# A change to a kernel

A Trainium2 kernel in raw Bass. Each change is traced through the code before it is run; then its result is given, and at the end why.

## The inputs

The reference program's inputs, by name, type and shape:

~~~text
x: float32 [6250, 256]
src: int32 [200000]
dst: int32 [200000]
edge_weight: float32 [200000]
L0_gnn_ln6_g: float32 [256]
L0_gnn_ln6_b: float32 [256]
L0_gnn_W6: float32 [256, 256]
L0_gnn_b6: float32 [256]
L0_gnn_ln7_g: float32 [256]
L0_gnn_ln7_b: float32 [256]
L0_gnn_W7: float32 [256, 256]
L0_gnn_b7: float32 [256]
L0_gnn_Wp: float32 [256, 256]
L0_gnn_bp: float32 [256]
L0_mix_Wq: float32 [256, 256]
L0_mix_Wk: float32 [256, 256]
L0_mix_Wv: float32 [256, 256]
L0_mix_Wm: float32 [256, 256]
L0_mix_W1: float32 [512, 512]
L0_mix_W2: float32 [512, 256]
L0_mix_g1: float32 [256]
L0_mix_b1: float32 [256]
L0_mix_g2: float32 [256]
L0_mix_b2: float32 [256]
L0_ffn_Wg: float32 [256, 8]
L0_ffn_bg: float32 [8]
L0_ffn_W1: float32 [8, 256, 512]
L0_ffn_b1: float32 [8, 512]
L0_ffn_W2: float32 [8, 512, 256]
L0_ffn_b2: float32 [8, 256]
~~~

## The kernel

This version passes the check below. Parts that the changes do not touch are left out, as marked.

~~~python
from contextlib import ExitStack
import numpy as np
import concourse.bass as bass
from concourse import mybir
ALU = mybir.AluOpType
ACT = mybir.ActivationFunctionType
AX = mybir.AxisListType
F32 = mybir.dt.float32
I32 = mybir.dt.int32
BF16 = mybir.dt.bfloat16
F16 = mybir.dt.float16
P = 128
N_NODES, N_EDGES, D = 6250, 200000, 256
KB = D // P
W = -(-N_NODES // P)
NCH = -(-N_EDGES // P)
# ... lines 17 to 25 left out
PACK = 4
FRONT = 8
NCOL = -(-(NCH + 1) // 8) * 8
# ... lines 29 to 31 left out
DCOL = NCOL + FRONT
EDGE_LINKS = 6
HEADS, HD = 8, 32
HPB = P // HD
NE, HID = 8, 512
HBLK = HID // P
EW_COLS = NE * (KB * HID + HBLK * D)
EW_STEP = -(-EW_COLS // W // 8) * 8
Z_UP, W_UP, H_UP = 1024.0, 1024.0, 256.0
HALVES = ((0, 0), (0, 1), (1, 0))
EPS = 1e-5
ATT_EPS = 1e-6
Q, QN = 4, P // 4
PARTS = 3
# ... lines 46 to 58 stand in the diff
ROOT_LINKS = 6 + 3 * NEWTON
assert (W - 1) % TURN == 0 and TURN % 2 == 0 and W % XG == 0 and Q * W <= 256 and DEG % PACK == 0 and PACK * QN == P
class Chain:
    def __init__(self, eng, sem, before, per, turn):
        self.eng, self.sem, self.before, self.per, self.turn, self.n = eng, sem, before, per, turn, 0
    def link(self, ins):
        self.n += 1
        ins.then_inc(self.sem, 1)
        self.eng.wait_ge(self.sem, self.turn * self.per + (self.before + self.n))
def gps_kernel(nc, x, src_cols, dst_cols, ew_cols, dst_rows, vecs, W6T, W7T, WpT, Wq, Wk, Wv, Wm, W1, W2,
               ln_cols, mix_cols, Wg, bg, eW, eb1, eb2, out):
    with ExitStack() as ctx:
        def sb(name, shape, dt=F32):
            return ctx.enter_context(nc.sbuf_tensor(name, shape, dt))
# ... lines 73 to 87 left out
        ident = sb("ident", [P, P])
        ones_row = sb("ones_row", [1, P])
        zero_tile = sb("zero_tile", [P, D])
# ... lines 91 to 99 left out
        dst_f = dst_all[:, FRONT:DCOL]
        ew = sb("ew", [P, NCOL])
        w6 = sb("w6", [P, KB, D]); w7 = sb("w7", [P, KB, D]); wp = sb("wp", [P, KB, D])
        wq = sb("wq", [P, KB, D]); wk = sb("wk", [P, KB, D]); wv = sb("wv", [P, KB, D]); wm = sb("wm", [P, KB, D])
        w1 = sb("w1", [P, 2 * KB, HID]); w2 = sb("w2", [P, HBLK, D])
        lncol = sb("lncol", [P, 4, KB])
        mixcol = sb("mixcol", [P, 2, KB])
        vec = sb("vec", [P, 6, D])
        hb = sb("hb", [1, 2, D])
        w1bias = sb("w1bias", [P, HBLK])
# ... lines 110 to 118 left out
        st_all = sb("st_all", [P, W, 6]); mean_all = sb("mean_all", [P, W]); var_all = sb("var_all", [P, W])
        deg_w = sb("deg_w", [P, W])
        rstd_all = sb("rstd_all", [P, W]); shift_all = sb("shift_all", [P, W]); rstd2_all = sb("rstd2_all", [P, W])
        two = [sb(f"two{i}", [P, 2 * W]) for i in range(4)]
        w_s1 = sb("w_s1", [P, W]); w_s2 = sb("w_s2", [P, W]); w_s3 = sb("w_s3", [P, W])
        dis = sb("dis", [P, W + 1])
# ... lines 125 to 135 left out
        u1 = sb("u1", [P, D]); u2 = sb("u2", [P, D]); u3 = sb("u3", [P, D]); u4 = sb("u4", [P, D]); u5 = sb("u5", [P, D])
# ... lines 137 to 143 left out
        bank = [ctx.enter_context(nc.psum_tensor(f"bank{i}", [P, 512], F32)) for i in range(8)]
# ... lines 145 to 149 left out
        def wide(b):
            return bank[b][:, 0:D]
# ... lines 152 to 154 left out
        flat_ss = ss[:, :, :].rearrange("p a b -> p (a b)")
        touch = [flat_ss[:, i * W * RB:(i + 1) * W * RB].rearrange("p (w b) -> p w b", w=W) for i in range(3)]
        assert 3 * W * RB <= S_SLOTS * P
        dst_i = dst_f[:, :].bitcast(I32)
        xh = experts[:, 0:W * D].rearrange("p (t d) -> p t d", t=W)
        class Carve:
            def __init__(self, flat, at, end):
                self.flat, self.at, self.end = flat, at, end
            def take(self, n, dt=F32):
                words = n if dt == F32 else -(-n // 2)
                piece = self.flat[:, self.at:self.at + words]
                self.at += words
                assert self.at <= self.end
                return piece if dt == F32 else piece.bitcast(dt)
        ffn_room = Carve(w1[:, :, :].rearrange("p k n -> p (k n)"), 0, 2 * KB * HID)
        hT = [hT0]
        hT_part = [[ffn_room.take(HBLK * P, F16).rearrange("p (j n) -> p j n", j=HBLK) for _ in range(2)] for _ in range(2)]
# ... lines 172 to 178 stand in the diff
        dst_qn = room.take(2 * DCOL, BF16).rearrange("p (a c) -> p a c", a=2)
        dst_q, dst_n = dst_qn[:, 0, :], dst_qn[:, 1, :]
        own_r = room.take(1); deg_x = room.take(W)
        iota_nc = room.take(P, BF16).rearrange("p (n c) -> p n c", n=QN)
        fold = room.take(Q * P).rearrange("p (q m) -> p q m", q=Q)
        pick = room.take(PACK)
        deg_m = room.take(W * Q).rearrange("p (t q) -> p t q", q=Q)
        zero_b, ohr, ew_r = room.take(P, BF16), room.take(P, BF16), room.take(PARTS, BF16)[:, 0:PARTS]
        rg = room.take(16 * W)[0:1, :].rearrange("p (a w) -> p a w", w=W)
        early = Carve(flat_gs, room.at, room.end)
# ... lines 189 to 200 stand in the diff
            return bank[4 * b][:, PARTS * Q * PACK:PARTS * Q * PACK + PARTS]
        block = ctx.enter_context(nc.Block())
        def expert_of(w, k):
            return (w, k + LATE) if k < NE - LATE else (w + 1, k - (NE - LATE))
# ... lines 205 to 218 left out
        def degree_table(eng, w):
            return lookup(eng, T_DN, w, 1, NCOL), lookup(eng, T_DBASE, w, 0, W * NCOL)
        @block.sync
        def _(sp):
            sp.dma_start(drow_i, dst_rows).then_inc(s["rows_in"], 16)
            for dst_t, src_t in ((dst_i, dst_cols), (ew[:, :], ew_cols), (src_row[:, :], src_cols)):
                sp.dma_start(dst_t, src_t).then_inc(s["edges_in"], 16)
            for i in range(0, W, XG):
                sp.dma_start(xh[:, i:i + XG, :],
# ... lines 228 to 250 stand in the diff
                sp.dma_start(rows(table, b), zero_tile[:, :]).then_inc(s["blank_out"], 16)
            def tile(t, b):
                r0 = sp.snap(t * P) if not isinstance(t, int) else t * P
                sp.wait_ge(s["xn_done"], t + 1)
                sp.dma_start(xn_d[bass.ds(r0, P), :], t_b[b][:, :]).then_inc(s[f"xn_out{b}"], 16)
            def h1_rows(g):
                sp.dma_start(h1_d[(g * XG + 1) * P:((g + 1) * XG + 1) * P, :].rearrange("(t p) d -> p t d", p=P),
                             xh[:, g * XG:(g + 1) * XG, :]).then_inc(s["h1_out"], 16)
            tile(0, 0)
            with sp.Fori(0, CUTS[2] // 2) as p:
                tile(2 * p + 1, 1)
                tile(2 * p + 2, 0)
            for g in range(2):
                sp.wait_ge(s["h_act"], (g + 1) * XG)
                h1_rows(g)
            with sp.Fori(CUTS[2] // 2, (W - 1) // 2) as p:
                tile(2 * p + 1, 1)
                tile(2 * p + 2, 0)
# ... lines 269 to 276 stand in the diff
            sp.wait_ge(s["kv_acc"], W)
            sp.wait_ge(s["h1_out"], 16 * (W // XG + 1))
            for b in range(2):
                sp.wait_ge(s[f"xn_out{b}"], 16 * ((W + 1 - b) // 2))
            sp.sem_inc(s["table1"], 1)
            sp.dma_start(hself[:, :], rows(h1_d, 1)).then_inc(s["self_in"], 16)
            sp.dma_start(u1[:, :], rows(xn_d, 0)).then_inc(s["xn_in"], 16)
            def window1(w, last=False):
# ... lines 285 to 303 left out
                if last:
                    sp.wait_ge(s["h2_out"], 16 * (W + 1))
                    sp.sem_inc(s["table2"], 1)
# ... lines 307 to 341 left out
        def _(pool):
# ... lines 343 to 379 left out
                                     base=HD - 1, pattern=[[HD, HPB]], channel_multiplier=-1))
            assert n == N_CONSTS
            pc = Chain(pool, s["pool_links"], 0, 0, 0)
            own_q, own_n = dst_q[:, FRONT:DCOL], dst_n[:, FRONT:DCOL]
# ... lines 384 to 397 stand in the diff
                after, off = degree_columns(pool, t)
                with pool.Fori(after - 1, lo + (OWN - DEG + FRONT), 1) as c:
                    pool.wait_ge(s["deg_rest_set"], c + off + 1)
                    pool.tensor_tensor(own_r, dst_all[:, bass.ds(c, 1)], win_first[:, bass.ds(t, 1)],
                                       ALU.subtract).then_inc(s["rest_own"], 1)
# ... lines 403 to 405 left out
                    pool.sem_inc(s["gate"], 1)
# ... lines 407 to 412 left out
            def gathers(layer, table):
                pool.wait_ge(s[f"table{layer + 1}"], 1)
                def chunks(w, some):
                    g = layer * W + w
                    for n in some:
# ... lines 418 to 423 left out
                        pool.indirect_dma_start(
                            gs[:, n, :], None, table[:, :],
                            bass.IndirectOffsetOnAxis(ap=idx_all[:, w, n:n + 1], axis=0),
                            element_offset=P * D).then_inc(s[f"main_in{n}"], 16)
                def rest(n_rest, base):
                    with pool.Fori(0, n_rest, 1) as i:
                        pool.wait_ge(s["idx_rest_set"], base + i + 1)
                        pool.sem_inc(s["gate"], 1)
                        pool.indirect_dma_start(
                            gr[:, :], None, table[:, :],
                            bass.IndirectOffsetOnAxis(ap=idx_r[:, 0:1], axis=0), element_offset=P * D).then_inc(s["rest_in"], 16)
# ... lines 435 to 444 left out
        def _(act):
            act.wait_ge(s["consts"], N_CONSTS)
            def xn_tile(t, b, p):
# ... lines 448 to 450 left out
                act.activation(t_b[b][:, :], xh[:, bass.ds(t, 1), :], ACT.Identity, scale=rstd_all[:, bass.ds(t, 1)],
                               bias=shift_all[:, bass.ds(t, 1)]).then_inc(s["xn_done"], 1)
            def turned(t):
                act.wait_ge(s["xn_tp"], t + 1)
                act.wait_ge(s["h_ps"], t)
                act.copy(xT[:, :, :], half(1)).then_inc(s["xT_set"], 1)
            def key_exp(t):
                act.wait_ge(s["k_ps"], t + 1)
                act.activation(u2[:, :], wide(3), ACT.Relu, scale=-1.0).then_inc(s["k_exp"], 1)
                act.wait_ge(s["k_exp"], 2 * t + 1)
                act.wait_ge(s["k_done"], t)
                act.activation(u3[:, :], u2[:, :], ACT.Exp, scale=-1.0).then_inc(s["k_exp"], 1)
            def scaled(t):
                act.activation(xh[:, bass.ds(t, 1), :], xh[:, bass.ds(t, 1), :], ACT.Copy,
                               scale=dis[:, bass.ds(t + 1, 1)]).then_inc(s["h_act"], 1)
            def degrees_out(i):
                act.wait_ge(s["deg_fold"], i + 1)
                act.copy(deg_w[:, CUTS[i]:CUTS[i + 1]], bank[2][:, 0:CUTS[i + 1] - CUTS[i]]).then_inc(s["deg_out"], 1)
            def pair(p, scale=None, out=None, part=1):
                for b in (0, 1):
                    t = 2 * p + b
                    key_exp(t)
                    if scale is not None:
                        act.wait_ge(s["dis_set"], part)
                        scaled(scale + 2 * b)
# ... lines 476 to 479 left out
                        xn_tile(t + 2, b, p + 1)
                    elif t + 2 < W:
                        act.wait_ge(s["kv_acc"], t + 1)
# ... lines 483 to 506 stand in the diff
            pair(first, out=0)
            pair(first + 1)
            with act.Fori(first + 2, second) as p:
                pair(p, scale=4 * p - 4 * (first + 2))
            n = 4 * (second - first - 2)
            pair(second, scale=n, out=1)
# ... lines 513 to 521 stand in the diff
            def next_h(w):
                act.wait_ge(s["z1_tp"], w + 1)
                act.wait_ge(s["h7_ps"], w)
                act.copy(zT[:, :, :], half(1)).then_inc(s["z1T_set"], 1)
            def next_h_scaled(w):
                act.wait_ge(s["h7_ps"], w + 1)
                act.wait_ge(s["h2_out"], 16 * w)
                act.activation(u4[:, :], wide(7), ACT.Copy, scale=dis[:, bass.ds(w, 1)]).then_inc(s["h2_done"], 1)
            with act.Fori(0, W) as w:
                act.wait_ge(s["xn1_tp"], w + 1)
                act.wait_ge(s["hh_ps"], w)
                act.copy(xT[:, :, :], half(5)).then_inc(s["xn1T_set"], 1)
# ... lines 534 to 536 left out
                act.copy(xn_keep[:, :], u1[:, :]).then_inc(s["xn_kept"], 1)
                act.wait_ge(s["experts_in"], 16 * (w + 1))
                act.activation(ew_part[0][:, bass.ds(w * EW_STEP, EW_STEP)], ew_in[:, :], ACT.Copy,
                               scale=W_UP).then_inc(s["ew_high"], 1)
# ... lines 541 to 543 left out
                act.copy(mT[:, :, :], half(5)).then_inc(s["msgT_set"], 1)
                next_h_scaled(w)
                act.wait_ge(s["mn_tp"], w + 1)
                act.copy(nT[:, :, :], half(5)).then_inc(s["mnT_set"], 1)
                act.wait_ge(s["hh_ps"], w + 1)
                act.wait_ge(s["y1_ps"], w)
                for j in range(HBLK):
                    act.activation(hT[0][:, j, :], bank[6][:, j * P:(j + 1) * P], ACT.Relu,
                                   bias=w1bias[:, j:j + 1]).then_inc(s["hr_done"], 1)
# ... lines 553 to 555 left out
            act.sem_inc(s["gelu_done"], HBLK * LATE)
            act.sem_inc(s["h_high"], LATE)
            def window2(w, epilogue=True):
                if epilogue:
                    act.wait_ge(s["x2_tp"], w + 1)
                    act.wait_ge(s["p_ps"], w)
                    act.copy(xT[:, :, :], half(1)).then_inc(s["x2T_set"], 1)
                for k in range(NE if epilogue else NE - LATE):
                    f, e = expert_of(w, k)
                    if epilogue and k == 3:
                        act.wait_ge(s["z3_tp"], w + 1)
                        act.wait_ge(s["zc_set"], w + 1)
                        act.copy(zT[:, :, :], half(1)).then_inc(s["zn_set"], 1)
                    if epilogue and k == 5:
                        act.wait_ge(s["mt_ps"], w + 1)
                        act.wait_ge(s["b2_ps"], w)
                        act.copy(maskT[:, :], bank[3][0:NE, P // 2:P // 2 + P]).then_inc(s["maskT_set"], 1)
                    act.wait_ge(s["hid_ps"], NE * f + e + 1)
                    if epilogue and k == NE - LATE - 1:
                        act.wait_ge(s["zn_set"], w + 1)
                        act.activation(nT_part[0][:, :, :], zT[:, :, :], ACT.Copy, scale=Z_UP).then_inc(s["zc_high"], 1)
                    act.wait_ge(s["y_ps"], NE * f + e + 1)
                    for j in range(HBLK):
                        act.activation(hid[e % 2][:, j, :], hid[e % 2][:, j, :], ACT.Gelu,
                                       scale=1.0 / (Z_UP * W_UP), bias=eb1c[:, e, j:j + 1]).then_inc(s["gelu_done"], 1)
                    act.wait_ge(s["gelu_done"], HBLK * (NE * f + e + 1))
                    act.activation(hT_part[e % 2][0][:, :, :], hid[e % 2], ACT.Copy,
                                   scale=H_UP).then_inc(s["h_high"], 1)
# ... lines 584 to 587 left out
        def inv_sqrt(dve, ch, v, minus_half, y, t):
            dve.tensor_scalar(minus_half, v, -0.5, None, ALU.mult)
            ch.link(dve.tensor_scalar(y.bitcast(I32), v.bitcast(I32), 1, None, ALU.arith_shift_right))
            ch.link(dve.tensor_scalar(y.bitcast(I32), y.bitcast(I32), -1.0, float(RSQRT_BITS), ALU.mult, ALU.add))
            for _ in range(NEWTON):
                ch.link(dve.tensor_tensor(t, y, y, ALU.mult))
                ch.link(dve.tensor_tensor(t, t, minus_half, ALU.mult))
                ch.link(dve.scalar_tensor_tensor(out=y, in0=t, scalar=1.5, in1=y, op0=ALU.add, op1=ALU.mult))
        def layer_norm(dve, ch, *tiles):
            n = len(tiles)
            for i, (xin, _) in enumerate(tiles):
                last = dve.bn_stats(st[:, 6 * i:6 * i + 6], xin)
            ch.link(last)
            dve.sem_inc(s["gate"], 1)
            for i in range(n):
                last = dve.bn_aggr(mv[:, 2 * i:2 * i + 2], st[:, 6 * i:6 * i + 6])
            ch.link(last)
            var, minus_half, rs, tmp = (rstd[:, i * n:(i + 1) * n] for i in range(4))
# ... lines 606 to 610 left out
        def _(dve):
# ... lines 612 to 625 left out
            dve.tensor_reduce(range_part[:, W:2 * W], touch[2], AX.X, ALU.max).then_inc(s["prep_set"], 1)
            ch.link(dve.tensor_scalar(touch[0], touch[0], float(NCH), None, ALU.mult))
            ch.link(dve.tensor_tensor(touch[0], touch[0], touch[1], ALU.subtract))
            dve.tensor_reduce(range_part[:, 0:W], touch[0], AX.X, ALU.max).then_inc(s["prep_set"], 1)
            dve.tensor_reduce(pick, ident[:, :].rearrange("p (n c) -> p c n", c=PACK), AX.X, ALU.add)
            for q in range(Q):
# ... lines 632 to 677 stand in the diff
            ch.link(dve.scalar_tensor_tensor(out=eq, in0=prev, scalar=float(LO_MIN + OWN - 1), in1=eq, op0=ALU.is_ge,
                                             op1=ALU.mult))
            ch.link(dve.scalar_tensor_tensor(out=shared, in0=gap, scalar=2.0, in1=eq, op0=ALU.is_ge, op1=ALU.mult))
            ch.link(dve.tensor_tensor(n_deg, lo, first, ALU.subtract))
            ch.link(dve.tensor_tensor(n_all, n_deg, shared, ALU.subtract))
            ch.link(dve.tensor_scalar(n_all, n_all, 1.0, None, ALU.max))
            ch.link(dve.tensor_scalar(n_deg, n_deg, float(OWN - DEG), 1.0, ALU.add, ALU.max))
# ... lines 685 to 704 left out
            dve.tensor_scalar(tab[:, T_SHARED, 0:W], spare, float(NO_EDGES), None, ALU.add).then_inc(t_set, 1)
            ch.link(dve.tensor_tensor(gap, lo, n_all, ALU.subtract))
            dve.tensor_scalar(tab[:, T_REST, 0:W], gap, 1.0, None, ALU.add).then_inc(t_set, 1)
            ch.link(dve.scalar_tensor_tensor(out=gap, in0=base, scalar=float(REST_FROM), in1=gap, op0=ALU.add,
                                             op1=ALU.subtract))
            dve.tensor_copy(tab[:, T_OFF, 0:W], gap).then_inc(t_set, 1)
            dve.tensor_scalar(tab[:, T_OFF2, 0:W], gap, total, None, ALU.add).then_inc(t_set, 1)
            ch.link(dve.scalar_tensor_tensor(out=spare2, in0=lo, scalar=float(OWN - DEG + FRONT), in1=n_deg, op0=ALU.add,
                                             op1=ALU.subtract))
# ... lines 714 to 719 stand in the diff
                if not isinstance(t, int) or t:
                    dve.wait_ge(s["deg_ps"], t - 1)
                dve.tensor_tensor(oh_q, dst_q[:, cols].unsqueeze(1).to_broadcast([P, Q, DEG]),
                                  iota_qb[:, bass.ds(t * Q, Q)].unsqueeze(2).to_broadcast([P, Q, DEG]),
                                  ALU.is_equal).then_inc(s["dve_deg"], 1)
            def degrees_weighted(t, b, lo, following=None):
                cols = bass.ds(lo + (OWN - DEG + FRONT), DEG)
                own_n = dst_n[:, cols].rearrange("p (g c) -> p g c", c=PACK)
# ... lines 728 to 739 left out
            def degrees_own(t, b):
# ... lines 741 to 743 left out
                dve.tensor_reduce(deg_x[:, bass.ds(t, 1)], rest_bank(b), AX.X, ALU.add).then_inc(s["deg_read"], 1)
            def degrees_sum(t, b):
                dve.wait_ge(s["deg_read"], t + 1)
                dve.tensor_reduce(deg_m[:, bass.ds(t, 1), :].rearrange("p t q -> p (t q)"),
                                  deg_own[b].rearrange("p (a q) c -> p q a c", q=Q), AX.XY, ALU.add).then_inc(s["deg_sum"], 1)
# ... lines 749 to 753 left out
            def key_sum(t):
                dve.wait_ge(s["k_done"], t + 1)
                dve.wait_ge(s["k_summed"], t + 1)
                dve.scalar_tensor_tensor(out=k_sum[:, :], in0=u1[:, :], scalar=valid[:, bass.ds(t, 1)], in1=k_sum[:, :],
                                         op0=ALU.mult, op1=ALU.add).then_inc(s["k_summed"], 1)
            def rows_h(t):
                dve.wait_ge(s["h_ps"], t + 1)
                dve.scalar_tensor_tensor(out=xh[:, bass.ds(t, 1), :].rearrange("p a b -> p (a b)"), in0=wide(7),
                                         scalar=rstd2_all[:, bass.ds(t, 1)], in1=u8[:, :], op0=ALU.mult,
                                         op1=ALU.add).then_inc(s["h_set"], 1)
            dve.wait_ge(s["weights_set"], 2)
# ... lines 765 to 771 left out
            def root_steps(i):
                v, minus_half, y, w = (a[:, CUTS[i]:CUTS[i + 1]] for a in (deg_w, w_s2, w_s1, w_s3))
                one = dis[:, 1 + CUTS[i]:1 + CUTS[i + 1]]
# ... lines 775 to 781 left out
                dve.tensor_scalar(one, v, 0.0, None, ALU.is_gt).then_inc(links, 1)
                yield
                dve.wait_ge(links, n + 2)
                dve.tensor_scalar(v, v, float(np.finfo(np.float32).tiny), None, ALU.max).then_inc(links, 1)
                yield
                dve.wait_ge(links, n + 3)
                dve.tensor_scalar(minus_half, v, -0.5, None, ALU.mult).then_inc(links, 1)
                yield
                dve.tensor_scalar(y.bitcast(I32), v.bitcast(I32), 1, None, ALU.arith_shift_right).then_inc(links, 1)
# ... lines 791 to 795 left out
                for k in range(NEWTON):
# ... lines 797 to 800 left out
                    dve.tensor_tensor(w, w, minus_half, ALU.mult).then_inc(links, 1)
# ... lines 802 to 806 left out
                dve.tensor_tensor(one, one, y, ALU.mult).then_inc(s["dis_set"], 1)
# ... lines 808 to 833 left out
            first, second = -(-CUTS[1] // TURN), -(-CUTS[2] // TURN)
            assert TURN * first <= CUTS[1] + 2 and TURN * second <= CUTS[2] + 2
            with dve.Fori(0, first) as p:
                tiles(p)
            tiles(first, 0)
            with dve.Fori(first + 1, second) as p:
                tiles(p)
# ... lines 841 to 846 stand in the diff
            ch.link(dve.scalar_tensor_tensor(out=deg, in0=deg, scalar=1.0, in1=deg_x[:, last_w], op0=ALU.add, op1=ALU.add))
            ch.link(dve.tensor_scalar(dis[:, 1 + CUTS[2]:], deg, 0.0, None, ALU.is_gt))
            ch.link(dve.tensor_scalar(deg, deg, float(np.finfo(np.float32).tiny), None, ALU.max))
            inv_sqrt(dve, ch, deg, mh, y, tmp)
# ... lines 851 to 861 stand in the diff
            for k in range(KB):
                dve.tensor_tensor(kvx[:, k, 0:P].rearrange("p (h d) -> p h d", h=HPB),
                                  half(3)[:, k, :].rearrange("p (h d) -> p h d", h=HPB),
                                  headmask[:, :].unsqueeze(2).to_broadcast([P, HPB, HD]), ALU.mult)
                last = dve.tensor_scalar(kvx[:, k, P:P + HPB], headmask[:, :], key_total[:, k:k + 1], None, ALU.mult)
            last.then_inc(s["kvx_set"], 1)
# ... lines 868 to 898 left out
            def window1(w, last=False):
# ... lines 900 to 902 left out
                for k in range(PIECES):
# ... lines 904 to 914 left out
                    if k == 0:
                        dve.wait_ge(s["q_ps"], w + 1)
                        dve.tensor_scalar(t_a[0][:, :], wide(2), 0.0, None, ALU.min).then_inc(s["q_min"], 1)
# ... lines 918 to 933 left out
                    if k == 4:
                        dve.wait_ge(s["m_ps"], w + 1)
                        layer_norm(dve, tc, (wide(4), u7[:, :]))[0].then_inc(s["mn_done"], 1)
# ... lines 937 to 941 left out
                    if k == 5:
                        piece = bass.ds(w * EW_STEP, EW_STEP)
                        dve.wait_ge(s["ew_high"], w + 1)
                        dve.scalar_tensor_tensor(out=ew_part[1][:, piece], in0=ew_in[:, :], scalar=W_UP,
                                                 in1=ew_part[0][:, piece], op0=ALU.mult,
                                                 op1=ALU.subtract).then_inc(s["ew_low"], 1)
# ... lines 948 to 990 left out
            dve.sem_inc(s["zc_set"], 1)
            dve.sem_inc(s["h_low"], LATE)
            dve.sem_inc(s["facc"], LATE + 1)
# ... lines 994 to 998 left out
            def hidden_low(w, e):
                dve.wait_ge(s["h_high"], NE * w + e + 1)
                dve.scalar_tensor_tensor(out=hT_part[e % 2][1][:, :, :], in0=hid[e % 2], scalar=H_UP,
                                         in1=hT_part[e % 2][0][:, :, :], op0=ALU.mult,
                                         op1=ALU.subtract).then_inc(s["h_low"], 1)
            def window2(w, msgs=True, epilogue=True):
# ... lines 1005 to 1008 left out
                for k in range(PIECES if epilogue else NE - LATE):
                    if k == NE - LATE:
                        dve.wait_ge(s["zc_high"], w + 1)
                        dve.scalar_tensor_tensor(out=nT_part[1][:, :, :], in0=zT[:, :, :], scalar=Z_UP,
                                                 in1=nT_part[0][:, :, :], op0=ALU.mult, op1=ALU.subtract).then_inc(s["zc_set"], 1)
# ... lines 1014 to 1037 left out
                    if epilogue and k == 1:
                        dve.wait_ge(s["p_ps"], w + 1)
                        dve.wait_ge(s["r_in"], 16 * (w + 1))
                        dve.tensor_tensor(u4[:, :], wide(4), u2[:, :], ALU.add).then_inc(s["x3_done"], 1)
# ... lines 1042 to 1055 left out
                    if k == NE - LATE + 2:
# ... lines 1057 to 1060 left out
                        dve.tensor_tensor(u8[:, :], wide(4), u4[:, :], ALU.add).then_inc(s["facc"], 1)
# ... lines 1062 to 1086 left out
        def _(pe):
            pe.sem_inc(s["main_used"], S_SLOTS)
            pe.sem_inc(s["rest_used"], REST_FROM + 1)
            pe.sem_inc(s["rest_set"], REST_FROM)
            pe.sem_inc(s["deg_rest_used"], REST_FROM + 1)
# ... lines 1092 to 1118 stand in the diff
                m.then_inc(done, 1)
            def by_rows(b, xt, wt, done, bias=None):
                if bias is not None:
                    mm(wide(b), ones_row[:, :], bias, True, False)
                for k in range(KB):
                    m = mm(wide(b), xt[:, k, :], wt[:, k, :], bias is None and k == 0, k == KB - 1)
# ... lines 1125 to 1138 left out
            def degrees_rest(b, n, base):
# ... lines 1140 to 1143 left out
                mm(bank[4 * b][0:1, D:D + 1], zero_b[:, 0:1], zero_b[:, 0:1], True, True).then_inc(s["deg_ps"], 1)
            def degrees_fold(i):
                pe.wait_ge(s["prep_set"], 2 + Q)
                pe.wait_ge(s["deg_sum"], CUTS[i + 1])
# ... lines 1148 to 1152 left out
            def tile(t):
                pe.wait_ge(s["xT_set"], t + 1)
                by_rows(3, xT, wk, s["k_ps"])
                pe.wait_ge(s["h_set"], t)
# ... lines 1157 to 1180 left out
            with pe.Fori(0, CUTS[1] // 2) as p:
                pair(p)
            pair(CUTS[1] // 2, 0)
            with pe.Fori(CUTS[1] // 2 + 1, CUTS[2] // 2) as p:
                pair(p)
            pair(CUTS[2] // 2, 1)
# ... lines 1187 to 1193 stand in the diff
            pe.wait_ge(s["kxT_set"], KB)
            for k in range(KB):
                for i in range(KB):
                    m = mm(half(3)[:, k, :], (u5, u6)[i][:, k * P:(k + 1) * P], wv[:, i, k * P:(k + 1) * P], i == 0, i == KB - 1)
# ... lines 1198 to 1205 left out
            def rest_messages(n, base):
                with pe.Fori(0, n, 1) as i:
                    pe.wait_ge(s["rest_set"], base + i + (REST_FROM + 1))
                    pe.wait_ge(s["rest_in"], (base + i) * 16 + 16)
                    mm(acc, sr[:, :], gr[:, :], False, True, skip_group_check=True).then_inc(s["rest_used"], 1)
# ... lines 1211 to 1227 left out
            def window1(w, last=False):
# ... lines 1229 to 1231 left out
                mm(acc, ident[:, :], hself[:, :], True, True).then_inc(s["self_used"], 1)
                for k in range(PIECES):
# ... lines 1234 to 1263 left out
                    if k == 6:
                        pe.wait_ge(s["mnT_set"], w + 1)
                        pe.wait_ge(s["hr_done"], HBLK * w)
# ... lines 1267 to 1273 left out
                    if k == 7:
# ... lines 1275 to 1280 left out
                        pe.wait_ge(s["hr_done"], HBLK * (w + 1))
# ... lines 1282 to 1289 left out
            pe.sem_inc(s["y_ps"], 2 + LATE)
            pe.sem_inc(s["hid_ps"], LATE)
# ... lines 1292 to 1311 left out
            def window2(w, msgs=True, epilogue=True):
# ... lines 1313 to 1316 left out
                for k in range(slots):
# ... lines 1318 to 1336 left out
                    if epilogue and k == 5:
                        pe.wait_ge(s["mask_done"], w + 1)
                        pe.transpose(bank[3][0:NE, P // 2:P // 2 + P], mask_n[:, :], ident[:, :]).then_inc(s["mt_ps"], 1)
                    if epilogue and k == 6:
                        pe.wait_ge(s["maskT_set"], w + 1)
                        pe.wait_ge(s["x3_done"], w + 1)
                        mm(wide(4), maskT[:, :], eb2r[:, :], True, True).then_inc(s["b2_ps"], 1)
# ... lines 1344 to 1356 left out
def kernel(**inputs):
# ... lines 1358 to 1361 left out
    def columns(e, **kw):
# ... lines 1363 to 1392 left out
~~~

## The check

Each version is built for the chip and then run in the instruction-level simulator with its race detector on. The run must end, and the outputs must be finite and agree with the reference within bounds. A version can fail by a data race, a semaphore race, a deadlock, NaN or inf, wrong values, a read of memory that it has not written, or a refusal by the build. The simulator fills memory that was never written with NaN and refuses most reads of bytes that still belong to an earlier tile.

## Change 1, to the kernel above

~~~diff
--- before.py
+++ after.py
@@ -46,13 +46,13 @@
 XG = 7
 X_FIRST = 3
 CUTS = (0, 4 * XG, 6 * XG, W)
-H_DVE = CUTS[2]
+H_DVE = CUTS[2] - XG
+H_BOTH = CUTS[2] + 4
 RSQRT_BITS = 0x5F3759DF
 NEWTON = 3
 LN_LINKS = 5 + 3 * NEWTON
 L1_LINKS = 2 * LN_LINKS + 6
-FIRST_LOADS = 4
-WEIGHT_LOADS = 16
+WEIGHT_LOADS = 20
 LATE = NE // 2
 N_CONSTS = 25
 TURN = 6
@@ -172,7 +172,7 @@
         nT_part = [ffn_room.take(KB * P, F16).rearrange("p (k n) -> p k n", k=KB) for _ in range(2)]
         tail = Carve(experts, W * D, W * EW_STEP)
         ew_parts = tail.take(DCOL * PARTS, BF16).rearrange("p (a c) -> p a c", a=PARTS)
-        range_part, range_top = tail.take(2 * W), tail.take(1)
+        range_part, range_all = tail.take(2 * W), tail.take(2 * W)
         cmin, cmax = tail.take(RB), tail.take(RB)
         room = Carve(flat_gs, 0, (SLOTS - 1) * D)
         wide_s = room.take(NCOL)
@@ -189,12 +189,11 @@
         drow_flat = early.take(RB * P)
         drow_i = drow_flat.bitcast(I32).rearrange("p (b e) -> p b e", b=RB)
         drow_f = drow_flat.rearrange("p (b e) -> p b e", b=RB)
-        ints_q, ints_n = (v[:, 0:NCOL].bitcast(I32) for v in (flat_ss, drow_flat))
+        ints_q, ints_n = (v[:, 0:NCOL].bitcast(I32) for v in (wide_s, drow_flat))
         oh_node = [room.take(QN * DEG, BF16).rearrange("p (g n c) -> p g n c", n=QN, c=PACK) for _ in range(2)]
         oh_q = room.take(Q * DEG, BF16).rearrange("p (q c) -> p q c", q=Q)
         oh_w = [room.take(PARTS * Q * DEG, BF16).rearrange("p (a q c) -> p a q c", a=PARTS, q=Q) for _ in range(2)]
         deg_own = [room.take(PARTS * Q * PACK).rearrange("p (a c) -> p a c", c=PACK) for _ in range(2)]
-        range_t, range_row = bank[4][0:2 * W, 0:P], bank[4][0:1, 2 * P:2 * P + 2 * W]
         def deg_bank(b):
             return bank[4 * b][:, 0:PARTS * Q * PACK]
         def rest_bank(b):
@@ -228,23 +227,20 @@
                              x[i * P:(i + XG) * P, :].rearrange("(t p) d -> p t d", p=P)
                              ).then_inc(s["x_first" if i < X_FIRST * XG else "x_in"], 16)
             n = 0
-            for t, a in ((w6, W6T), (w7, W7T), (wk, Wk)):
-                sp.dma_start(t[:, :, :], a.rearrange("(k p) n -> p k n", p=P)).then_inc(s["weights_first"], 16)
-            with nc.allow_non_contiguous_dma(reason="a few columns"):
-                sp.dma_start(lncol[:, :, :], ln_cols).then_inc(s["weights_first"], 16)
-            for t, a in ((wp, WpT), (wq, Wq), (wv, Wv), (wm, Wm), (w1, W1), (w2, W2)):
+            for t, a in ((w6, W6T), (w7, W7T), (wp, WpT), (wq, Wq), (wk, Wk), (wv, Wv), (wm, Wm), (w1, W1), (w2, W2)):
                 sp.dma_start(t[:, :, :], a.rearrange("(k p) n -> p k n", p=P)).then_inc(s["weights_in"], 16)
                 n += 1
             for i in range(5):
                 sp.dma_start(vec[:, i, :], vecs[i:i + 1, :].to_broadcast([P, D])).then_inc(s["weights_in"], 16)
                 n += 1
             with nc.allow_non_contiguous_dma(reason="a few columns"):
+                sp.dma_start(lncol[:, :, :], ln_cols).then_inc(s["weights_in"], 16)
                 sp.dma_start(mixcol[:, :, :], mix_cols).then_inc(s["weights_in"], 16)
                 sp.dma_start(wg[:, :, :], Wg.rearrange("(k p) n -> p k n", p=P)).then_inc(s["weights_in"], 16)
                 sp.dma_start(bgr[:, :], bg.to_broadcast([P, NE])).then_inc(s["weights_in"], 16)
                 sp.dma_start(eb1c[:, :, :], eb1).then_inc(s["weights_in"], 16)
                 sp.dma_start(eb2r[:, :], eb2).then_inc(s["weights_in"], 16)
-                n += 5
+                n += 6
             assert n == WEIGHT_LOADS
             sp.wait_ge(s["consts"], N_CONSTS)
             for table, b in ((xn_d, W), (h1_d, 0), (h1_d, W + 1), (h2_d, W + 1), (x1_d, W), (r_d, 0)):
@@ -269,8 +265,11 @@
             for g in range(2, H_DVE // XG):
                 sp.wait_ge(s["h_act"], (g + 1) * XG)
                 h1_rows(g)
-            for t, n in ((H_DVE, 4), (H_DVE + 4, XG - 4)):
-                sp.wait_ge(s["h_dve"], t + n - H_DVE)
+            for t, n in ((H_DVE, XG), (CUTS[2], H_BOTH - CUTS[2]), (H_BOTH, W - H_BOTH)):
+                if t < H_BOTH:
+                    sp.wait_ge(s["h_dve"], t + n - H_DVE)
+                else:
+                    sp.wait_ge(s["h_act"], H_DVE + n)
                 sp.dma_start(h1_d[(t + 1) * P:(t + n + 1) * P, :].rearrange("(t p) d -> p t d", p=P),
                              xh[:, t:t + n, :]).then_inc(s["h1_out"], 16)
             sp.wait_ge(s["blank_out"], 16 * 6)
@@ -384,14 +383,16 @@
             part = [ew_parts[:, a, FRONT:DCOL] for a in range(PARTS)]
             pool.wait_ge(s["edges_in"], 16 * 3)
             pc.link(pool.tensor_copy(part[0], ew[:, :]))
+            pool.wait_ge(s["prep_set"], 2)
+            pool.partition_all_reduce(range_all, range_part, P, bass.bass_isa.ReduceOp.max).then_inc(s["range_max"], 1)
+            pool.wait_ge(s["prep_set"], 2 + Q + 2)
+            pool.tensor_copy(own_q, ints_q)
+            pool.tensor_copy(own_n, ints_n)
+            pc.link(pool.tensor_copy(dst_f[:, :], dst_i))
             pc.link(pool.tensor_tensor(wide_s, ew[:, :], part[0], ALU.subtract))
             pc.link(pool.tensor_copy(part[1], wide_s))
             pc.link(pool.tensor_tensor(wide_s, wide_s, part[1], ALU.subtract))
             pc.link(pool.tensor_copy(part[2], wide_s))
-            pool.wait_ge(s["prep_set"], 2 + Q + 2)
-            pool.tensor_copy(own_q, ints_q)
-            pool.tensor_copy(own_n, ints_n)
-            pc.link(pool.tensor_copy(dst_f[:, :], dst_i))
             assert pc.n == EDGE_LINKS
             def degrees_rest(t):
                 lo = own_column(pool, t)
@@ -483,24 +484,21 @@
                         xn_tile(t + 2, b, p + 1)
                     if scale is not None:
                         scaled(scale + 2 * b + 1)
-            act.wait_ge(s["shift_ps"], 2)
+            act.wait_ge(s["shift_ps"], 3)
             act.copy(hb[:, 0, :], bank[1][0:1, 0:D])
             act.copy(hb[:, 1, :], bank[2][0:1, 0:D])
+            act.copy(w1bias[:, :], bank[3][:, 0:HBLK])
             for k in range(KB):
                 act.activation(w6[:, k, :], w6[:, k, :], ACT.Copy, scale=lncol[:, 0, k:k + 1])
-                a = act.activation(w7[:, k, :], w7[:, k, :], ACT.Copy, scale=lncol[:, 2, k:k + 1])
+                act.activation(w7[:, k, :], w7[:, k, :], ACT.Copy, scale=lncol[:, 2, k:k + 1])
+                a = act.activation(w1[:, KB + k, :], w1[:, KB + k, :], ACT.Copy, scale=mixcol[:, 0, k:k + 1])
             a.then_inc(s["weights_set"], 1)
-            act.wait_ge(s["shift_ps"], 3)
+            act.wait_ge(s["shift_ps"], 4)
             act.copy(u8[:, :], wide(2)).then_inc(s["weights_set"], 1)
             act.wait_ge(s["stats_set"], 1)
             xn_tile(0, 0, 0)
             xn_tile(1, 1, 0)
-            act.wait_ge(s["shift_ps"], 4)
-            act.copy(w1bias[:, :], bank[3][:, 0:HBLK])
             turned(0)
-            for k in range(KB):
-                a = act.activation(w1[:, KB + k, :], w1[:, KB + k, :], ACT.Copy, scale=mixcol[:, 0, k:k + 1])
-            a.then_inc(s["weights_set"], 1)
             first, second = CUTS[1] // 2, CUTS[2] // 2
             with act.Fori(0, first) as p:
                 pair(p)
@@ -513,9 +511,13 @@
             pair(second + 1, scale=n + 4)
             assert n + 8 == CUTS[1]
             pair(second + 2, scale=n + 8, part=2)
+            for t in range(n + 12, H_DVE):
+                scaled(t)
             degrees_out(2)
             key_exp(W - 1)
-            with act.Fori(n + 12, H_DVE) as t:
+            act.wait_ge(s["dis_set"], len(CUTS) - 1)
+            act.wait_ge(s["h_set"], W)
+            for t in range(H_BOTH, W):
                 scaled(t)
             act.wait_ge(s["kv_acc"], W)
             act.copy(u6[:, :], wide(6)).then_inc(s["kxT_set"], 1)
@@ -632,46 +634,20 @@
                 dve.tensor_reduce(fold[:, q, q * QN:(q + 1) * QN], ident[:, :].rearrange("p (n c) -> p n c", c=PACK), AX.X,
                                   ALU.add).then_inc(s["prep_set"], 1)
             dve.wait_ge(s["edges_in"], 16 * 3)
-            dve.wait_ge(s["prep_set"], 2)
             dve.tensor_scalar(ints_q, dst_i, QN.bit_length() - 1, None, ALU.arith_shift_right).then_inc(s["prep_set"], 1)
             dve.tensor_scalar(ints_n, dst_i, QN - 1, None, ALU.bitwise_and).then_inc(s["prep_set"], 1)
-            dve.wait_ge(s["range_max"], 1)
-            dve.tensor_reduce(range_top[0:2 * W, :], range_t, AX.X, ALU.max).then_inc(s["range_top"], 1)
             for g in range(W // XG):
                 dve.wait_ge(s["x_first" if g < X_FIRST else "x_in"], 16 * (X_FIRST if g < X_FIRST else W // XG - X_FIRST))
                 for t in range(g * XG, (g + 1) * XG):
                     dve.bn_stats(st_all[:, t, :], xh[:, t, :]).then_inc(s["bn_all"], 1)
-            dve.wait_ge(s["bn_all"], W)
-            def stat(i):
-                return st_all[:, :, i]
-            dve.tensor_tensor(w_s1[:, :], stat(1), stat(4), ALU.subtract)
-            dve.tensor_tensor(w_s2[:, :], stat(2), stat(5), ALU.add)
-            ch.link(dve.tensor_tensor(mean_all[:, :], stat(1), stat(4), ALU.add))
-            dve.tensor_scalar(mean_all[:, :], mean_all[:, :], 0.5, None, ALU.mult)
-            ch.link(dve.scalar_tensor_tensor(out=w_s1[:, :], in0=w_s1[:, :], scalar=0.25, in1=w_s1[:, :], op0=ALU.mult,
-                                             op1=ALU.mult))
-            ch.link(dve.scalar_tensor_tensor(out=var_all[:, :], in0=w_s2[:, :], scalar=1.0 / D, in1=w_s1[:, :],
-                                             op0=ALU.mult, op1=ALU.add))
-            both, minus_half, root, tmp = (v[:, :] for v in two)
-            one, onto = slice(0, W), slice(W, 2 * W)
-            ch.link(dve.tensor_scalar(both[:, one], var_all[:, :], EPS, None, ALU.add))
-            ch.link(dve.scalar_tensor_tensor(out=both[:, onto], in0=both[:, one], scalar=EPS, in1=var_all[:, :],
-                                             op0=ALU.mult, op1=ALU.add))
-            inv_sqrt(dve, ch, both, minus_half, root, tmp)
-            dve.tensor_copy(rstd_all[:, :], root[:, one])
-            dve.scalar_tensor_tensor(out=shift_all[:, :], in0=mean_all[:, :], scalar=-1.0, in1=root[:, one], op0=ALU.mult,
-                                     op1=ALU.mult)
-            ch.link(dve.tensor_tensor(rstd2_all[:, :], root[:, one], root[:, onto], ALU.mult))
-            ch.link(dve.tensor_tensor(rstd2_all[:, :], rstd2_all[:, :], both[:, one], ALU.mult))
-            dve.sem_inc(s["stats_set"], 1)
-            dve.wait_ge(s["range_max"], 2)
+            dve.wait_ge(s["range_max"], 1)
             def row(i):
                 return rg[:, i, :]
             first, last, prev, lo, eq, gap, shared, n_all, n_deg = (row(i) for i in range(9))
-            ch.link(dve.tensor_scalar(first, range_row[:, 0:W], -1.0, float(NCH), ALU.mult, ALU.add))
-            dve.tensor_scalar(last, range_row[:, W:2 * W], -1.0, None, ALU.add)
+            ch.link(dve.tensor_scalar(first, range_all[0:1, 0:W], -1.0, float(NCH), ALU.mult, ALU.add))
+            dve.tensor_scalar(last, range_all[0:1, W:2 * W], -1.0, None, ALU.add)
             dve.memset(rg[:, 2, 0:1], -1.0)
-            ch.link(dve.tensor_scalar(rg[:, 2, 1:W], range_row[:, W:2 * W - 1], -1.0, None, ALU.add))
+            ch.link(dve.tensor_scalar(rg[:, 2, 1:W], range_all[0:1, W:2 * W - 1], -1.0, None, ALU.add))
             ch.link(dve.tensor_scalar(lo, last, float(1 - OWN), float(LO_MIN), ALU.add, ALU.max))
             dve.tensor_tensor(eq, first, prev, ALU.is_equal)
             ch.link(dve.tensor_tensor(gap, lo, prev, ALU.subtract))
@@ -714,6 +690,29 @@
             dve.tensor_scalar(tab[:, T_DREST, 0:W], spare2, 1.0, None, ALU.add).then_inc(t_set, 1)
             dve.scalar_tensor_tensor(out=tab[:, T_DOFF, 0:W], in0=base_deg, scalar=float(REST_FROM), in1=spare2,
                                      op0=ALU.add, op1=ALU.subtract).then_inc(t_set, 1)
+            dve.wait_ge(s["bn_all"], W)
+            def stat(i):
+                return st_all[:, :, i]
+            dve.tensor_tensor(w_s1[:, :], stat(1), stat(4), ALU.subtract)
+            dve.tensor_tensor(w_s2[:, :], stat(2), stat(5), ALU.add)
+            ch.link(dve.tensor_tensor(mean_all[:, :], stat(1), stat(4), ALU.add))
+            dve.tensor_scalar(mean_all[:, :], mean_all[:, :], 0.5, None, ALU.mult)
+            ch.link(dve.scalar_tensor_tensor(out=w_s1[:, :], in0=w_s1[:, :], scalar=0.25, in1=w_s1[:, :], op0=ALU.mult,
+                                             op1=ALU.mult))
+            ch.link(dve.scalar_tensor_tensor(out=var_all[:, :], in0=w_s2[:, :], scalar=1.0 / D, in1=w_s1[:, :],
+                                             op0=ALU.mult, op1=ALU.add))
+            both, minus_half, root, tmp = (v[:, :] for v in two)
+            one, onto = slice(0, W), slice(W, 2 * W)
+            ch.link(dve.tensor_scalar(both[:, one], var_all[:, :], EPS, None, ALU.add))
+            ch.link(dve.scalar_tensor_tensor(out=both[:, onto], in0=both[:, one], scalar=EPS, in1=var_all[:, :],
+                                             op0=ALU.mult, op1=ALU.add))
+            inv_sqrt(dve, ch, both, minus_half, root, tmp)
+            dve.tensor_copy(rstd_all[:, :], root[:, one])
+            dve.scalar_tensor_tensor(out=shift_all[:, :], in0=mean_all[:, :], scalar=-1.0, in1=root[:, one], op0=ALU.mult,
+                                     op1=ALU.mult)
+            ch.link(dve.tensor_tensor(rstd2_all[:, :], root[:, one], root[:, onto], ALU.mult))
+            ch.link(dve.tensor_tensor(rstd2_all[:, :], rstd2_all[:, :], both[:, one], ALU.mult))
+            dve.sem_inc(s["stats_set"], 1)
             dve.wait_ge(s["tab_set"], TABLES)
             def degrees_quarter(t, lo):
                 cols = bass.ds(lo + (OWN - DEG + FRONT), DEG)
@@ -841,6 +840,10 @@
             tiles(second, 1)
             assert TURN * (second + 1) == W - 1
             degrees_sum(W - 1, 0)
+            dve.wait_ge(s["dis_set"], 2)
+            dve.wait_ge(s["h_set"], CUTS[2])
+            for t in range(H_DVE, CUTS[2]):
+                dve.tensor_scalar(xh[:, t, :], xh[:, t, :], dis[:, t + 1:t + 2], None, ALU.mult).then_inc(s["h_dve"], 1)
             last_w = slice(CUTS[2], W)
             dve.wait_ge(s["deg_out"], len(CUTS) - 1)
             deg, y, mh, tmp = (v[:, last_w] for v in (deg_w, w_s1, w_s2, w_s3))
@@ -851,11 +854,11 @@
             dve.tensor_tensor(dis[:, 1 + CUTS[2]:], dis[:, 1 + CUTS[2]:], y, ALU.mult).then_inc(s["dis_set"], 1)
             keys(W - 1)
             rows_h(W - 1)
-            key_sum(W - 1)
             dve.wait_ge(s["dis_set"], len(CUTS) - 1)
             dve.wait_ge(s["h_set"], W)
-            for t in range(H_DVE, W):
+            for t in range(CUTS[2], H_BOTH):
                 dve.tensor_scalar(xh[:, t, :], xh[:, t, :], dis[:, t + 1:t + 2], None, ALU.mult).then_inc(s["h_dve"], 1)
+            key_sum(W - 1)
             dve.wait_ge(s["kv_acc"], W)
             dve.tensor_copy(u5[:, :], wide(5)).then_inc(s["kxT_set"], 1)
             dve.wait_ge(s["deg_fold"], len(CUTS))
@@ -1092,27 +1095,22 @@
             pe.sem_inc(s["deg_rest_set"], REST_FROM + 1)
             pe.sem_inc(s["rest_own"], REST_FROM)
             pe.wait_ge(s["consts"], N_CONSTS)
+            pe.wait_ge(s["weights_in"], 16 * WEIGHT_LOADS)
             def mm(out_ap, lhsT, rhs, first, last, **kw):
                 return pe.matmul(out_ap, lhsT, rhs, start=first, stop=last, **kw)
-            pe.wait_ge(s["prep_set"], 2)
-            pe.transpose(range_t, range_part, ident[:, :]).then_inc(s["range_max"], 1)
-            pe.wait_ge(s["range_top"], 1)
-            pe.transpose(range_row, range_top[0:2 * W, :], ident[0:2 * W, 0:2 * W]).then_inc(s["range_max"], 1)
-            pe.wait_ge(s["weights_first"], 16 * FIRST_LOADS)
             for i, wt in enumerate((w6, w7)):
                 for k in range(KB):
                     m = mm(bank[1 + i][0:1, 0:D], lncol[:, 2 * i + 1, k:k + 1], wt[:, k, :], k == 0, k == KB - 1)
                 m.then_inc(s["shift_ps"], 1)
-            for k in range(KB):
-                mm(wide(5 + k), zero_tile[:, 0:P], zero_tile[:, :], True, True)
-            pe.wait_ge(s["weights_set"], 1)
-            mm(wide(2), ones_row[:, :], hb[:, 0, :], True, True).then_inc(s["shift_ps"], 1)
-            pe.wait_ge(s["weights_in"], 16 * WEIGHT_LOADS)
             for j in range(HBLK):
                 for k in range(KB):
                     m = mm(bank[3][:, j:j + 1], w1[:, KB + k, j * P:(j + 1) * P], mixcol[:, 1, k:k + 1], k == 0,
                            k == KB - 1)
             m.then_inc(s["shift_ps"], 1)
+            for k in range(KB):
+                mm(wide(5 + k), zero_tile[:, 0:P], zero_tile[:, :], True, True)
+            pe.wait_ge(s["weights_set"], 1)
+            mm(wide(2), ones_row[:, :], hb[:, 0, :], True, True).then_inc(s["shift_ps"], 1)
             def flip(b, src, done):
                 for k in range(KB):
                     m = pe.transpose(half(b)[:, k, :], src[:, k * P:(k + 1) * P], ident[:, :])
@@ -1187,7 +1185,6 @@
             pair(CUTS[2] // 2 + 1)
             pair((W - 1) // 2 - 1, last=True)
             key_rows(W - 1, 0)
-            pe.wait_ge(s["weights_set"], 3)
             pe.wait_ge(s["k_summed"], W + 1)
             for k in range(KB):
                 mm(key_total[:, k:k + 1], k_sum[:, k * P:(k + 1) * P], valid[:, 0:1], True, True)
~~~

### Trace

1. Hunks in order.
 - Constants: `H_DVE` 42→35, new `H_BOTH`=46, `FIRST_LOADS` gone, `WEIGHT_LOADS`=20.
 - `range_top` (1 word) becomes `range_all` (2W words) in `tail`.
 - `ints_q` moves from `flat_ss` to `wide_s`; the `range_t`/`range_row` views of bank 4 go.
 - SP: weight loads all count on `weights_in`; the last h1 stores wait on `h_dve` and `h_act`.
 - Pool: `partition_all_reduce` added; edge copies reordered.
 - ACT: `w1bias` and the `w1` scaling move before `weights_set`; scaled tiles change.
 - DVE: `range_top` reduce gone; stats block moved after the tables; h scaling split; `key_sum(W - 1)` moved.
 - PE: transposes gone, waits reordered, `weights_set` 3 wait dropped.

2. Sizes. W=49, CUTS=(0,28,42,49). NCH=1563, NCOL=1568, DCOL=1576. `tail` starts at 12544; EW_COLS=16384, EW_STEP=336, end 16464, so 3920 words. `ew_parts` takes 2364 and the two range pieces 196. `cmin`/`cmax` add 2·RB; RB's definition is left out, but 1360 words remain and `take` asserts the end. The growth of 97 words is small.

3. Do the weight counts agree? 9 matrices + 5 `vec` rows + 6 in the last group = 20 = `WEIGHT_LOADS`, and the PE waits for 320 before reading `lncol`, `w6`, `w7`, `w1`, `mixcol`. A full count means all these loads have landed.

4. Shift chain. PE increments `shift_ps` after w6 (1), w7 (2) and w1 (3). ACT waits for 3, copies banks 1, 2 and 3, scales `w6`, `w7`, `w1`, then gives `weights_set` 1. PE waits for that before overwriting `wide(2)` and gives 4. ACT waits for 4, copies `u8`, giving `weights_set` 2, which DVE's `weights_set` 2 needs. No printed line still asks for 3. The PE's later reads of `w1` follow its own wait for `weights_set` 1, whose increment sits on the last scaling of `w1`. Bank 3 is next written by `by_rows(3, ...)`, behind `xT_set`, which ACT gives after its `w1bias` copy.

5. Range. DVE gives `prep_set` 1 and 2 on the two reduces that fill both halves of `range_part`. Pool waits for 2, reduces over 128 partitions, and gives `range_max` 1, for which DVE waits before it reads `range_all[0:1, ...]`. The operands are SBUF, which Pool may use, and cross-partition reduction is its work. The result is a per-column maximum in partition 0, the value formerly in `range_row`.

6. Can `wide_s` be clobbered between `ints_q` and `own_q`? DVE writes it before `prep_set` 8 (2+4+2). Pool waits for `2 + Q + 2` = 8, copies `own_q`, `own_n` and `dst_f`, and only after the link on `dst_f` writes `wide_s`. The link's increment sits on the copy of `dst_f`, which Pool issues after those of `own_q` and `own_n`, and Pool waits for it, so the WAR on `wide_s` is ordered. The dropped DVE wait for `prep_set` 2 guarded `flat_ss`, which `touch` shares; `ints_q` no longer lies there. `ints_n` is in `drow_flat`, as earlier; the reads of `drow_f` are in left-out lines, ahead of linked work on `touch`. Links: part[0], dst_f, wide_s, part[1], wide_s, part[2] = 6 = `EDGE_LINKS`.

7. The moved stats block. It writes `w_s1`, `w_s2`, `two`, `rstd_all` and so on, waits for `bn_all` W, and still ends in `stats_set`. ACT's `xn_tile(0, 0, 0)` waits for that. The tables wait for Pool's `range_max`, which needs only `prep_set` 2 and `edges_in`; no cycle arises.

8. ACT scaling. first=14, second=21, n=20. The loop scales 0..19, then 20..23, 24..27, 28..31, then `range(32, 35)`, making 35. The tail scales 46, 47, 48 after `dis_set` 3 and `h_set` 49, for a total `h_act` of 38. SP asks for 7, 14, ..., 35, then `H_DVE + n` = 35+3 = 38. DVE scales 35..41 (7) and 42..45 (4); SP asks for 7 and 11. Stores: 5 groups + 3 = 8 = `W // XG + 1`.

9. Do those waits deadlock? ACT's `dis_set` 3 needs DVE past `deg_out` 3, which ACT gave in `degrees_out(2)`. DVE's `keys(W - 1)` needs `key_exp(W - 1)`, issued before ACT's new wait. The early DVE loop needs `dis_set` 2, which ACT's `part=2` pair also needs before ACT can reach `degrees_out(2)`, so it comes from `tiles`. `dis` columns 36..42 belong to part 2. It progresses.

10. The moved `key_sum(W - 1)`. It reads `in0=u1[:, :]`. Who overwrites u1 next? SP: `sp.dma_start(u1[:, :], rows(xn_d, 0))`. What stands before it: `blank_out`, `kv_acc` W, `h1_out` 128, `xn_out`. Previously `key_sum` was ahead of the scaling loop on DVE, so `h_dve` 11 implied it had finished. Now DVE's order is tiles 42..45, the eleventh `h_dve` increment, then `key_sum`. SP's wait for `h_dve` 11 is met by the instruction in front of `key_sum`.

11. Does another wait close it? `h_act` 38 needs `h_set` 49 and `dis_set` 3, both given before `key_sum`. `kv_acc` W is the PE's count for the last tile; its line is left out, but the printed order is `key_rows(W - 1, 0)` and only then `pe.wait_ge(s["k_summed"], W + 1)`. The `xn_out` and `blank_out` counts belong to DMAs that do not depend on it. `k_summed` therefore reaches the PE alone, after the count SP uses. Nothing printed orders the read of u1 before the DMA's write.

12. By time, the last two stores cost about 2 µs each, as the Trainium skill on DMA gives the fixed cost, so `key_sum` would usually read first and the values would come out right. That is timing, not a semaphore path: DMAs run apart from DVE, and a detector that follows waits sees an unordered read and write of u1.

13. Forecast: counts, room, banks and the new Pool reduce hold. The one open fault is DVE's `key_sum(W - 1)` reading `u1` against SP's load into `u1`, which only the position of `key_sum` used to cover. The left-out `kv_acc` line could in principle cover it, but the separate later `k_summed` wait speaks against that. A data race is the expected failure.

Verdict before the run: it fails with a data race (chance of passing: 22 in 100).

### Result

The version failed with a data race.

~~~text
RaceCondition: Single-core race (core 0)
WRITE(u1) without proper synchronization with prior op READ(u1) which is DVE instruction #688, but this WRITE is only synchronized with DVE instructions through #687. The current op is SDMA packets on HWDGE queue of SP (qSPDynamicHW) engines 0,1,2,3,4,5,6,7,8,9,10,11,12,13,14,15 (#95 on engine 0).
Prior Instruction I-18573 : DVE TensorScalarPtr wait:S[k_summed]>=49 out=[dt.float32@u4_set:[[256, 128], [1, 256]]] in=[dt.float32@u1_set:[[256, 128], [1, 256]], dt.float32@valid_set+48:[[49, 128], [1, 1]], dt.float32@u4_set:[[256, 128], [1, 256]]] op0=AluOpType.mult reverse0=False op1=AluOpType.add reverse1=False apply_transpose=False is_tensor_scalar_addr=False is_scalar_tensor_tensor=True is_tensor_tensor_scan=False negate_second_output=False  update:S[k_summed]++1
Current Instruction I-177 :  SP DMACopy out=[dt.float32@u1_set:[[256, 128], [1, 256]]] in=[dt.float32@xn_d_set:[[256, 128], [1, 256]]] queue=qSPDynamicHW mode=Copy oob_is_err=True cce_op=AluOpType.bypass single_packet=False ant_dge_precooked=True  update:S[xn_in]+=16
~~~

## Trying a fix

Steps 10 and 11 found this fault. DVE #688 is `key_sum(W - 1)`, with `k_summed` at least 49, reading `u1`; SP's load into `u1` is ordered only through DVE #687. A repair must order that load after the fiftieth `k_summed` count; an SP wait does so and keeps the moved `key_sum`.

~~~diff
--- before.py
+++ after.py
@@ -280,4 +280,5 @@
             sp.sem_inc(s["table1"], 1)
             sp.dma_start(hself[:, :], rows(h1_d, 1)).then_inc(s["self_in"], 16)
+            sp.wait_ge(s["k_summed"], W + 1)
             sp.dma_start(u1[:, :], rows(xn_d, 0)).then_inc(s["xn_in"], 16)
             def window1(w, last=False):
~~~

The last `key_sum` waits for 49 and raises `k_summed` to 50, the count that the PE already awaits as `W + 1`. SP's new wait therefore covers the last read of `u1`. `key_sum(W - 1)` needs nothing that SP issues later, so no cycle appears. `table1` and the `hself` load stay ahead of the wait. The remaining risk is a second race that the first one hid, likely in lines left out. Chance of passing: 87 in 100.

The patched version passed the check.

The run confirms that the added SP wait closes the reported race and that no further fault shows in the simulator; the patched version was not run on a chip. The patch cures the fault and keeps every line of the change. It gives up only the overlap of SP's `u1` load, and of what SP issues behind it, with `key_sum(W - 1)`.

## Why change 1 failed

The rule, from the message: a DMA's write is refused unless waits order it after every earlier read of those bytes by another engine's compute instruction. Before change 1, `key_sum(W - 1)` stood ahead of the whole `h_dve` loop, and SP's wait for 46 + 3 - 42 = 7 on that semaphore covered it, since VectorE is a strict FIFO.

On a chip the engines are independent and unsynchronised access is a real hazard, so a late `key_sum` could sum the new contents of `u1`. The 2 µs stores make that rare, likely; not run.

The trace in hindsight. Steps 10 and 11 decided it.

Step 11 is false in one phrase, "`k_summed` therefore reaches the PE alone": `key_sum` itself has `dve.wait_ge(s["k_summed"], t + 1)`. Only the last value, 50, is awaited by the PE alone in the printed lines of the failing version. SP had no printed wait on it, so the finding stands, and the patched version adds that wait.

Step 10 misstates one count, in "so `h_dve` 11 implied it had finished". Before change 1 `H_DVE` was 42, so `h_dve` rose only to 7, and SP's wait for 7 implied it. The argument is unchanged.

Step 11 also rested on the left-out `kv_acc` line, which the message settles: that wait does not cover the read. Step 12's timing remains a guess. Steps 6 and 9 leaned on left-out lines for `drow_f` and `keys`. The patched version keeps the new Pool reduce, the counts and the reordered copies, so in the simulator those doubts are closed.

To carry over. When an instruction is moved past the increments of a semaphore that another queue awaits, list the buffers that it reads or writes, and check that every later conflicting access from another queue, by a DMA or by a compute instruction, is still ordered after it, directly or through other waits.
